# A change to a kernel

A Trainium2 kernel in Tile for eight cores. Each change is traced through the code before it is run; then its result is given, and at the end why.

## The inputs

From the reference program:

~~~python
kernel_name = 'mk_conv_preact_d1_conv_nhwc64_9be2af'
_drawn_inputs = setup_float32
def setup_float32(seed: int = 0):
    np.random.seed(seed)
    _w = jnp.asarray
    def _rec_inputs():
        import jax
        import jax.numpy as jnp
        _gk = jax.random.key(0)
        x = -0.0001246 + 0.9999 * jax.random.normal(jax.random.fold_in(_gk, 1), (8192, 9, 9, 64), jnp.float32)
        return x
    x = _rec_inputs()
    def _L0_conv_setup():
        import jax, jax.numpy as jnp
        import numpy as np
        WS, STRIDE, GRID, HW = (3, 2, 4, 9)
        HEADS, HEAD_DIM, DIM = (4, 16, 64)
        INNER = HEADS * HEAD_DIM
        BATCH = 8192
        _RI = (np.arange(GRID) * STRIDE)[:, None] + np.arange(WS)[None, :]
        _coords = np.array([[x, y] for x in range(WS) for y in range(WS)])
        _REL = _coords[None, :, :] - _coords[:, None, :] + (WS - 1)
        key = jax.random.key(0)
        ks = jax.random.split(key, 6)
        return {'x': jax.random.normal(ks[0], (BATCH, HW, HW, DIM), jnp.float32), 'w_qkv': jax.random.normal(ks[1], (3 * INNER, DIM), jnp.float32) * 0.05, 'pos_embedding': jax.random.normal(ks[2], (2 * WS - 1, 2 * WS - 1), jnp.float32), 'w1': jax.random.normal(ks[3], (DIM // 2, INNER), jnp.float32) * 0.05, 'b1': jnp.zeros((DIM // 2,), jnp.float32), 'ln_g': jnp.ones((DIM // 2,), jnp.float32), 'ln_b': jnp.zeros((DIM // 2,), jnp.float32), 'w2': jax.random.normal(ks[4], (DIM, DIM // 2), jnp.float32) * 0.05, 'b2': jnp.zeros((DIM,), jnp.float32)}
    _L0_conv_all = _L0_conv_setup()
    _L0_conv_in = {k: v for k, v in _L0_conv_all.items() if k in ('w_qkv', 'pos_embedding', 'w1', 'b1', 'ln_g', 'ln_b', 'w2', 'b2', )}
    del _L0_conv_all
    return {
        "x": x,
        "L0_conv_w_qkv": _L0_conv_in["w_qkv"],
        "L0_conv_pos_embedding": _L0_conv_in["pos_embedding"],
        "L0_conv_w1": _L0_conv_in["w1"],
        "L0_conv_b1": _L0_conv_in["b1"],
        "L0_conv_ln_g": _L0_conv_in["ln_g"],
        "L0_conv_ln_b": _L0_conv_in["ln_b"],
        "L0_conv_w2": _L0_conv_in["w2"],
        "L0_conv_b2": _L0_conv_in["b2"],
    }
def setup_float32(seed=0):
    import zlib
    import numpy as np
    out = dict(_drawn_inputs(seed))
    spreads = {'L0_conv_b1': (0.0, 0.1),
     'L0_conv_ln_g': (1.0, 0.2),
     'L0_conv_ln_b': (0.0, 0.442),
     'L0_conv_b2': (0.0, 0.1)}
    factors = {}
    for name, (base, spread) in spreads.items():
        noise = np.random.default_rng([zlib.crc32(name.encode()), seed]).standard_normal(out[name].shape)
        drawn = base * np.exp(spread * noise) if base else spread * noise
        out[name] = jnp.asarray(drawn.astype(out[name].dtype))
    for name, factor in factors.items():
        out[name] = (out[name] * factor).astype(out[name].dtype)
    return out
def setup_inputs():
    return {k: jnp.asarray(v).astype(jnp.bfloat16) for k, v in setup_float32(0).items()}
~~~

## The kernel

This version passes the check below.

~~~python
import numpy as np
import concourse.bass as bass
from concourse import mybir
from concourse.libnrt import PhysicalAddress
from concourse.replica_groups import get_dma_mask_from_physical, logical_to_physical_core_id
BF = mybir.dt.bfloat16
F32 = mybir.dt.float32
ACT = mybir.ActivationFunctionType
ALU = mybir.AluOpType
AX = mybir.AxisListType
NCORE = 8
T = 128
NT = 8
BLK = 32
SAFE_LO = 2.0 ** -40
SAFE_HI = 2.0 ** 60
BIAS_MAX = 40.0
def input_shard_spec():
    return {}
def _consts():
    c = {}
    c["ident"] = np.eye(128, dtype=np.float32)
    p = np.arange(128)
    sec, ch = p // 64, p % 64
    same = (ch[:, None] // 2 == ch[None, :] // 2).astype(np.float32)
    c["gsum0"] = same * (sec[:, None] == 0)
    c["gsum1"] = same
    blk = (p[:, None] // 32 == p[None, :] // 32).astype(np.float32)
    c["mean32"] = blk / 32.0
    c["cent32"] = np.eye(128, dtype=np.float32) - blk / 32.0
    z = np.zeros((108, 8, 32), np.float32)
    for m in range(8):
        for h in range(4):
            z[27 * h:27 * h + 27, m, 8 * h + m] = 1.0
    c["zden"] = z.reshape(108, 256)
    oh = np.zeros((25, 36, 27), np.float32)
    mk = np.zeros((27, 36), np.float32)
    for gx in range(4):
        for r in range(3):
            for s in range(3):
                col = gx * 9 + r * 3 + s
                for rj in range(3):
                    for sj in range(3):
                        j = rj * 9 + 2 * gx + sj
                        oh[(rj - r + 2) * 5 + (sj - s + 2), col, j] = 1.0
                        mk[j, col] = 1.0
    c["oneh"] = oh.reshape(25, 972)
    c["wmask"] = mk
    w = np.zeros((128, 9, 2, 2, 2, 2), np.float32)
    for q in range(128):
        hd = q % 64
        for i in range(9):
            rs = (64 * i + hd) % 9
            r, s = rs // 3, rs % 3
            for dr in range(2):
                for ds in range(2):
                    yp, xp = r - 2 * dr, s - 2 * ds
                    if yp in (0, 1) and xp in (0, 1) and not (dr == 0 and r == 2) and not (ds == 0 and s == 2):
                        w[q, i, dr, ds, yp, xp] = 1.0
    c["w1mask"] = w.reshape(128, 144)
    return c
class K:
    pass
def _setup(tc, nc, ins, k, pool, spool, pp, dpool):
    cn = _consts()
    def const(name):
        a = cn[name]
        d = nc.inline_tensor(a, name="cst_" + name)
        t = pool.tile(list(a.shape), BF, name="c_" + name)
        nc.gpsimd.dma_start(out=t[:], in_=d[:, :])
        return t
    k.ident = const("ident")
    k.gsum0 = const("gsum0")
    k.gsum1 = const("gsum1")
    k.mean32 = const("mean32")
    cent = const("cent32")
    k.zden = const("zden")
    oneh = const("oneh")
    wmask = const("wmask")
    w1mask = const("w1mask")
    wq, w1, w2 = ins["L0_conv_w_qkv"], ins["L0_conv_w1"], ins["L0_conv_w2"]
    wqs = pool.tile([64, 3, 64], BF, name="wqs")
    nc.sync.dma_start(out=wqs[:], in_=wq[:, :].rearrange("(t o) c -> o t c", t=3))
    k.wbd = []
    for t in range(3):
        pt = pp.tile([128, 2, 1024], BF, name="ptw", tag="g")
        nc.tensor.transpose(pt[0:64, 0, 0:64], wqs[:, t, :], k.ident[0:64, 0:64])
        nc.tensor.transpose(pt[64:128, 0, 0:64], wqs[:, t, :], k.ident[0:64, 0:64])
        wb = pool.tile([128, 128], BF, name=f"wbd{t}")
        nc.vector.memset(wb[:], 0.0)
        nc.vector.tensor_copy(out=wb[0:64, 0:64], in_=pt[0:64, 0, 0:64])
        nc.vector.tensor_copy(out=wb[64:128, 64:128], in_=pt[64:128, 0, 0:64])
        k.wbd.append(wb)
    w1s = pool.tile([32, 64], BF, name="w1s")
    nc.sync.dma_start(out=w1s[:], in_=w1[:, :])
    pw = pp.tile([128, 2, 512], F32, name="pw1", tag="g")
    nc.tensor.matmul(pw[0:64, 0, 0:32], lhsT=w1s[:], rhs=cent[0:32, 0:32], start=True, stop=True)
    w1r = pool.tile([64, 9, 32], BF, name="w1r")
    nc.vector.tensor_copy(out=w1r[:], in_=pw[0:64, 0:1, 0:32].to_broadcast([64, 9, 32]))
    dr = dpool.tile([576, 32], BF, name="w1rep")
    nc.sync.dma_start(out=dr[:, :].rearrange("(c r) o -> c r o", r=9), in_=w1r[:])
    gt = pool.tile([128, 9, 32], BF, name="w1gat")
    for hf in range(2):
        nc.sync.dma_start(out=gt[64 * hf:64 * hf + 64], in_=dr[:, :].rearrange("(i p) o -> p i o", p=64))
    k.w4 = pool.tile([128, 9, 16, 32], BF, name="w4")
    for i in range(9):
        nc.vector.tensor_tensor(
            out=k.w4[:, i], in0=gt[:, i:i + 1, :].to_broadcast([128, 16, 32]),
            in1=w1mask[:, 16 * i:16 * i + 16, None].to_broadcast([128, 16, 32]), op=ALU.mult)
    w2s = pool.tile([64, 32], BF, name="w2s")
    nc.sync.dma_start(out=w2s[:], in_=w2[:, :])
    k.w2bd = pool.tile([128, 256], BF, name="w2bd")
    nc.vector.memset(k.w2bd[:], 0.0)
    pt2 = pp.tile([128, 2, 1024], BF, name="ptw2", tag="g")
    for cl in range(4):
        nc.tensor.transpose(pt2[32 * cl:32 * cl + 32, 0, 0:64], w2s[:], k.ident[0:64, 0:64])
    for cl in range(4):
        nc.vector.tensor_copy(out=k.w2bd[32 * cl:32 * cl + 32, 64 * cl:64 * cl + 64], in_=pt2[32 * cl:32 * cl + 32, 0, 0:64])
    vb = pool.tile([128, 3], BF, name="vb")
    for j, nm in enumerate(("L0_conv_b1", "L0_conv_ln_g", "L0_conv_ln_b")):
        for cl in range(4):
            nc.scalar.dma_start(out=vb[32 * cl:32 * cl + 32, j:j + 1], in_=ins[nm][:].unsqueeze(1))
    pb = pp.tile([128, 2, 512], F32, name="pb", tag="g")
    nc.tensor.matmul(pb[:, 0, 0:1], lhsT=cent[:], rhs=vb[:, 0:1], start=True, stop=True)
    k.vec = pool.tile([128, 4], F32, name="vec")
    nc.vector.tensor_copy(out=k.vec[:, 0:1], in_=pb[:, 0, 0:1])
    nc.vector.tensor_copy(out=k.vec[:, 1:3], in_=vb[:, 1:3])
    nc.vector.memset(k.vec[:, 3:4], 1e-5)
    k.b1c, k.lng, k.lnb, k.eps = (k.vec[:, j:j + 1] for j in range(4))
    k.b2 = pool.tile([128, 64], BF, name="b2")
    nc.sync.dma_start(out=k.b2[:], in_=ins["L0_conv_b2"][:].unsqueeze(0).to_broadcast([128, 64]))
    pos = pool.tile([25, 1], BF, name="pos")
    nc.sync.dma_start(out=pos[:], in_=ins["L0_conv_pos_embedding"][:, :].rearrange("a b -> (a b)").unsqueeze(1))
    pe = pp.tile([128, 2, 512], F32, name="pe", tag="g")
    for col in range(36):
        nc.tensor.matmul(pe[0:27, 0, col:col + 1], lhsT=oneh[:, 27 * col:27 * col + 27],
                         rhs=pos[:], start=True, stop=True)
    k.biasv = pool.tile([27, 36], F32, name="biasv")
    nc.vector.tensor_copy(out=k.biasv[:], in_=pe[0:27, 0, 0:36])
    ef = pool.tile([27, 36], F32, name="ef")
    nc.scalar.activation(out=ef[:], in_=k.biasv[:], func=ACT.Exp)
    k.expb = pool.tile([108, 36], BF, name="expb")
    eb = pool.tile([27, 36], BF, name="eb")
    nc.vector.tensor_tensor(out=eb[:], in0=ef[:], in1=wmask[:], op=ALU.mult)
    for h in range(4):
        nc.sync.dma_start(out=k.expb[27 * h:27 * h + 27], in_=eb[:])
    k.safe = pool.tile([128, 144], F32, name="safe")
    nc.gpsimd.memset(k.safe[:], 1.0)
    k.kbd = []
    k.vbd = []
    for j in range(2):
        kb = pool.tile([128, 2, 2, 4, 27, 16], BF, name=f"kbd{j}")
        nc.gpsimd.memset(kb[:].rearrange("p m a b c d -> p (m a b c d)").bitcast(mybir.dt.uint32), 0)
        k.kbd.append(kb)
        vb_ = pool.tile([108, 2, 2, 64, 2, 16], BF, name=f"vbd{j}")
        nc.vector.memset(vb_[:].rearrange("p a b c d e -> p (a b c d e)").bitcast(mybir.dt.uint32), 0)
        k.vbd.append(vb_)
    k.blkno = 0
def _front(nc, k, xsrc):
    st = K()
    st.x = k.px.tile([T, 5184], BF, name="x")
    nc.sync.dma_start(out=st.x[:], in_=xsrc)
    xt = k.pxt.tile([128, 45, T], BF, name="xt")
    xv = st.x[:].rearrange("p (a c) -> p a c", c=64)
    for c0 in range(0, 45, 16):
        n = min(16, 45 - c0)
        pt = k.pg.tile([128, 2, 1024], BF, name="pt", tag="g")
        for j in range(n):
            q = c0 + j
            for s in range(2):
                nc.tensor.transpose(pt[64 * s:64 * s + 64, j // 8, (j % 8) * 128:(j % 8) * 128 + 128], xv[:, q + 36 * s, :], k.ident[:])
        nc.vector.tensor_copy(out=xt[:, c0:c0 + n, :], in_=pt[:].rearrange("p a b -> p (a b)")[:, 0:n * 128].rearrange("p (a b) -> p a b", b=128))
    yield st
    ps = k.pg.tile([128, 2, 512], F32, name="pstat", tag="g")
    for q in range(45):
        nc.tensor.matmul(ps[:, 0, 0:T], lhsT=(k.gsum0 if q < 9 else k.gsum1)[:], rhs=xt[:, q, :], start=(q == 0), stop=(q == 44))
    m = k.psm.tile([128, T], BF, name="m")
    nc.scalar.activation(out=m[:], in_=ps[:, 0, 0:T], func=ACT.Copy, scale=1.0 / 162.0)
    ps2 = k.pg.tile([128, 2, 512], F32, name="pstat2", tag="g")
    for c0 in range(0, 45, 9):
        nc.vector.tensor_tensor(out=xt[:, c0:c0 + 9], in0=xt[:, c0:c0 + 9], in1=m[:, None, :].to_broadcast([128, 9, T]), op=ALU.subtract)
        sq = k.psm.tile([128, 9, T], BF, name="sq")
        nc.gpsimd.tensor_tensor(out=sq[:], in0=xt[:, c0:c0 + 9], in1=xt[:, c0:c0 + 9], op=ALU.mult)
        for j in range(9):
            q = c0 + j
            nc.tensor.matmul(ps2[:, 0, 0:T], lhsT=(k.gsum0 if q < 9 else k.gsum1)[:], rhs=sq[:, j, :], start=(q == 0), stop=(q == 44))
    lv = k.psm.tile([128, T], F32, name="lv")
    nc.scalar.activation(out=lv[:], in_=ps2[:, 0, 0:T], func=ACT.Ln, scale=1.0 / 162.0, bias=k.eps)
    rs = k.psm.tile([128, T], BF, name="rs")
    nc.scalar.activation(out=rs[:], in_=lv[:], func=ACT.Exp, scale=-0.5)
    for c0 in range(0, 45, 15):
        nc.vector.tensor_tensor(out=xt[:, c0:c0 + 15], in0=xt[:, c0:c0 + 15], in1=rs[:, None, :].to_broadcast([128, 15, T]), op=ALU.mult)
    st.xn = xt
    yield st
    st.q = k.pq.tile([128, 45, T], BF, name="q")
    st.k = k.pk.tile([128, 2, 4, 45, 16], BF, name="k")
    for c0 in range(0, 45, 8):
        n = min(8, 45 - c0)
        for which in range(2):
            pt = k.pg.tile([128, 2, 512], F32, name="pqk", tag="g")
            for j in range(0, n, 4):
                w = min(4, n - j)
                nc.tensor.matmul(pt[:, j // 4, 0:w * 128], lhsT=k.wbd[which][:], rhs=xt[:, c0 + j:c0 + j + w, :], start=True, stop=True)
            src = pt[:].rearrange("p a b -> p (a b)")[:, 0:n * 128]
            if which == 0:
                nc.scalar.activation(out=st.q[:, c0:c0 + n, :], in_=src.rearrange("p (a b) -> p a b", b=128), func=ACT.Copy)
            else:
                nc.vector.tensor_copy(out=st.k[:].rearrange("p m b q i -> p q (m b) i")[:, c0:c0 + n], in_=src.rearrange("p (a b i) -> p a b i", b=8, i=16))
    nc.gpsimd.tensor_tensor(out=xv, in0=xv, in1=k.b2[:, None, :].to_broadcast([128, 81, 64]), op=ALU.add)
    st.g = k.pgl.tile([128, T, 25], BF, name="g")
    yield st
def _block_a(nc, k, st, b):
    bk = K()
    kbd, vbd = k.kbd[k.blkno % 2], k.vbd[k.blkno % 2]
    k.blkno += 1
    bk.vbd = vbd
    for h in range(4):
        for s in range(2):
            p0 = 64 * s + 16 * h
            for gyy in range(2):
                nc.sync.dma_start(out=kbd[p0:p0 + 16, :, gyy, h].rearrange("p m j n -> p m (j n)"),
                                  in_=st.k[p0:p0 + 16, :, b, 18 * gyy:18 * gyy + 27].rearrange("p m j n -> p m (j n)"))
    vs = k.pv.tile([90, 64, 2, 16], BF, name="vs")
    xp = st.xn[:].rearrange("p q (m i) -> p (q m) i", m=2)
    for n0 in range(0, 16, 8):
        pt = k.pg.tile([128, 2, 512], F32, name="pv", tag="g")
        for n in range(8):
            nc.tensor.matmul(pt[0:90, n // 4, (n % 4) * 128:(n % 4) * 128 + 128],
                             lhsT=xp[:, :, 16 * b + n0 + n], rhs=k.wbd[2][:], start=True, stop=True)
        nc.vector.tensor_copy(
            out=vs[:].rearrange("p f s n -> p n s f")[:, n0:n0 + 8],
            in_=pt[0:90].rearrange("p a (n s f) -> p (a n) s f", s=2, f=64))
    for gyy in range(2):
        for h in range(4):
            for im in range(2):
                s0 = 36 * gyy + im
                nc.sync.dma_start(
                    out=vbd[27 * h:27 * h + 27, im, gyy, 16 * h:16 * h + 16],
                    in_=vs[s0:s0 + 53:2, 16 * h:16 * h + 16])
    bk.p = k.pp_.tile([108, 16, 2, 144], BF, name="p")
    qv = st.q[:].rearrange("p (y x) i -> p y x i", x=9)
    for n0 in range(0, 16, 3):
        nn = min(3, 16 - n0)
        sp = k.ps.tile([128, 2, 512], F32, name="s", tag="s")
        for n in range(nn):
            for im in range(2):
                for s in range(2):
                    for gyy in range(2):
                        img = 64 * im + 16 * b + n0 + n
                        co = ((n * 2 + im) * 2 + gyy) * 36
                        y0 = 2 * gyy
                        base = qv[64 * s:64 * s + 64, y0:y0 + 3, :, img]
                        ap = [list(z) for z in base.ap]
                        rows, cols = ap[1], ap[2]
                        mvap = bass.AP(tensor=base.tensor, offset=base.offset,
                                       ap=[ap[0], [cols[0] * 2, 4], [rows[0], 3], [cols[0], 3]])
                        nc.tensor.matmul(sp[0:108, s, co:co + 36],
                                         lhsT=kbd[64 * s:64 * s + 64, im, gyy, :, :, n0 + n].rearrange("p h j -> p (h j)"),
                                         rhs=mvap, start=True, stop=True)
        pv = bk.p[:, n0:n0 + nn].rearrange("p n m (s f) -> p s (n m) f", s=2)
        nc.scalar.activation(out=pv, in_=sp[0:108, :, 0:nn * 144].rearrange("p s (a f) -> p s a f", f=72), func=ACT.Exp, scale=0.25)
        fl = bk.p[:, n0:n0 + nn].rearrange("p n m (u f) -> p (n m u) f", f=36)
        nc.vector.tensor_tensor(out=fl, in0=fl, in1=k.expb[:, None, :].to_broadcast([108, nn * 8, 36]), op=ALU.mult)
    pd = k.pg.tile([128, 2, 512], F32, name="pden", tag="g")
    for im in range(2):
        for n in range(16):
            ct = im * 2 + n // 8
            mm = n % 8
            nc.tensor.matmul(pd[32 * ct:32 * ct + 32, 0, 0:144], lhsT=k.zden[:, 32 * mm:32 * mm + 32], rhs=bk.p[:, n, im, :],
                             start=(mm == 0), stop=(mm == 7))
    den = k.psm.tile([128, 144], F32, name="den")
    nc.vector.tensor_copy(out=den[:], in_=pd[:, 0, 0:144])
    lg = k.psm.tile([128, 144], F32, name="lg")
    nc.scalar.activation(out=lg[:], in_=den[:], func=ACT.Ln)
    rec = k.psm.tile([128, 144], BF, name="rec")
    nc.scalar.activation(out=rec[:], in_=lg[:], func=ACT.Exp, scale=-1.0)
    sd = k.pd.tile([4, 4, 8, 144], BF, name="recd")
    nc.sync.dma_start(out=sd[:].rearrange("c h m f -> (c h m) f"), in_=rec[:])
    bk.rb = k.prb.tile([128, 16, 144], BF, name="rb")
    for im in range(2):
        for h in range(4):
            p0 = 64 * im + 16 * h
            nc.sync.dma_start(out=bk.rb[p0:p0 + 16].rearrange("p (a m) f -> p a (m f)", m=8),
                              in_=sd[2 * im:2 * im + 2, h].rearrange("a m f -> a (m f)").unsqueeze(0).to_broadcast([16, 2, 1152]))
    return bk
def _block_b(nc, k, st, bk, b):
    o = k.po.tile([128, 16, 144], BF, name="o")
    for n0 in range(0, 16, 6):
        nn = min(6, 16 - n0)
        pn = k.pg.tile([128, 2, 512], F32, name="pn", tag="g")
        for n in range(nn):
            for im in range(2):
                for gy in range(4):
                    co = (n % 3) * 144 + gy * 36
                    nc.tensor.matmul(pn[64 * im:64 * im + 64, n // 3, co:co + 36],
                                     lhsT=bk.vbd[:, im, gy % 2, :, gy // 2, n0 + n],
                                     rhs=bk.p[:, n0 + n, im, 36 * gy:36 * gy + 36], start=True, stop=True)
        if nn == 6:
            nc.vector.tensor_tensor(out=o[:, n0:n0 + 6].rearrange("p (a n) f -> p a (n f)", a=2), in0=pn[:, :, 0:432],
                                    in1=bk.rb[:, n0:n0 + 6].rearrange("p (a n) f -> p a (n f)", a=2), op=ALU.mult)
        else:
            for a in range((nn + 2) // 3):
                w = min(3, nn - 3 * a)
                nc.vector.tensor_tensor(out=o[:, n0 + 3 * a:n0 + 3 * a + w].rearrange("p n f -> p (n f)"), in0=pn[:, a, 0:144 * w],
                                        in1=bk.rb[:, n0 + 3 * a:n0 + 3 * a + w].rearrange("p n f -> p (n f)"), op=ALU.mult)
    ov = o[:].rearrange("p n (y x i) -> p n y x i", y=4, x=4)
    hp = k.pg.tile([128, 2, 512], F32, name="hp", tag="g")
    first = True
    for i in range(9):
        for dr in range(2):
            for ds in range(2):
                for im in range(2):
                    hv = hp[:, im, 0:400].rearrange("p (n y x) -> p n y x", y=5, x=5)
                    nc.tensor.matmul(hv[:, :, dr:dr + 4, ds:ds + 4],
                                     lhsT=k.w4[64 * im:64 * im + 64, i, 8 * dr + 4 * ds:8 * dr + 4 * ds + 4, :],
                                     rhs=ov[64 * im:64 * im + 64, :, :, :, i],
                                     start=(i == 0 and dr == 0 and ds == 0), stop=(i == 8 and dr == 1 and ds == 1),
                                     skip_group_check=True)
    hs = k.pln.tile([128, 2, 400], BF, name="hs")
    nc.scalar.activation(out=hs[:], in_=hp[:, :, 0:400], func=ACT.Square, bias=k.b1c)
    pv = k.pg.tile([128, 2, 512], F32, name="pvar", tag="g")
    for im in range(2):
        nc.tensor.matmul(pv[:, im, 0:400], lhsT=k.mean32[:], rhs=hs[:, im], start=True, stop=True)
    lv = k.pln.tile([128, 2, 400], F32, name="hlv")
    nc.scalar.activation(out=lv[:], in_=pv[:, :, 0:400], func=ACT.Ln, bias=k.eps)
    rs = k.pln.tile([128, 2, 400], BF, name="hrs")
    nc.scalar.activation(out=rs[:], in_=lv[:], func=ACT.Exp, scale=-0.5)
    gv = st.g[:].rearrange("p (m b n) e -> p m b (n e)", m=2, b=4)[:, :, b]
    nc.vector.scalar_tensor_tensor(out=gv, in0=hp[:, :, 0:400], scalar=k.b1c, in1=rs[:], op0=ALU.add, op1=ALU.mult)
def _tail(nc, k, st):
    gf = st.g[:].rearrange("p a b -> p (a b)")
    nc.scalar.activation(out=gf, in_=gf, func=ACT.Gelu, scale=k.lng, bias=k.lnb)
    xv = st.x[:].rearrange("p (y x c) -> p y x c", x=9, c=64)
    for ey in range(5):
        pt = k.pg.tile([128, 2, 512], F32, name="pw2", tag="g")
        pf = pt[:].rearrange("p a b -> p (a b)")
        for ex in range(4):
            nc.tensor.matmul(pf[:, 256 * ex:256 * ex + 256], lhsT=st.g[:, :, 5 * ey + ex], rhs=k.w2bd[:], start=True, stop=True)
        pe = pf.rearrange("p (x y f) -> p x y f", y=2, f=128)
        for yp in range(2):
            y = 2 * ey + yp
            if y > 8:
                continue
            dst = xv[:, y, 0:8].rearrange("p (a b) c -> p a (b c)", b=2)
            nc.vector.tensor_tensor(out=dst, in0=pe[:, :, yp], in1=dst, op=ALU.add)
    pt = k.pg.tile([128, 2, 512], F32, name="pw2", tag="g")
    for ey in range(5):
        nc.tensor.matmul(pt[:].rearrange("p a b -> p (a b)")[:, 128 * ey:128 * ey + (128 if ey < 4 else 64)].rearrange("p (a b) -> p a b", b=64),
                         lhsT=st.g[:, :, 5 * ey + 4], rhs=k.w2bd[:].rearrange("p (y x c) -> p y x c", y=2, x=2)[:, 0:(2 if ey < 4 else 1), 0, :], start=True, stop=True)
    nd = pt[:].rearrange("p a b -> p (a b)")
    dst = xv[:, 0:8, 8, :]
    nc.vector.tensor_tensor(out=dst, in0=nd[:, 0:512].rearrange("p (a b) -> p a b", b=64), in1=dst, op=ALU.add)
    nc.vector.tensor_tensor(out=xv[:, 8, 8, :], in0=nd[:, 512:576], in1=xv[:, 8, 8, :], op=ALU.add)
def _pools(tc, es, k):
    def sb(name, bufs):
        return es.enter_context(tc.sbuf_pool(name=name, bufs=bufs))
    k.pc = sb("pc", 1)
    k.px = sb("px", 2)
    k.pxt = sb("pxt", 2)
    k.pq = sb("pq", 1)
    k.pk = sb("pk", 1)
    k.pv = sb("pv", 2)
    k.pp_ = sb("pp", 2)
    k.prb = sb("prb", 2)
    k.po = sb("po", 1)
    k.pgl = sb("pgl", 1)
    k.pln = sb("pln", 1)
    k.psm = sb("psm", 2)
    k.ps = es.enter_context(tc.psum_pool(name="ps", bufs=2))
    k.pg = es.enter_context(tc.psum_pool(name="pg", bufs=2))
    k.pd = es.enter_context(tc.tile_pool(name="pd", bufs=4, space=bass.MemoryType.DRAM))
def main_loop(tc, nc, k, xsrc, emit, nt):
    sts = {}
    def front(t):
        for s in _front(nc, k, xsrc(t)):
            sts[t] = s
            yield
    for _ in front(0):
        pass
    for t in range(nt):
        fr = front(t + 1) if t + 1 < nt else iter(())
        st = sts[t]
        prev = None
        for b in range(4):
            bk = _block_a(nc, k, st, b)
            if prev is not None:
                _block_b(nc, k, st, prev, b - 1)
            prev = bk
            if b < 3:
                next(fr, None)
        _block_b(nc, k, st, prev, 3)
        _tail(nc, k, st)
        emit(t, st.x)
CHUNKS = ((0, 2), (2, 4), (4, 6), (6, 7), (7, 8))
def _chip_root(arm):
    rank = arm.logical % NCORE
    phys = logical_to_physical_core_id(arm.logical - rank, arm.node_id_4)
    pa = PhysicalAddress.from_phys(phys, node_id=arm.node_id_4)
    return rank, pa, get_dma_mask_from_physical(arm.pa.phys, phys)
def _mask_of(arm, rank):
    src = logical_to_physical_core_id(arm.logical - arm.logical % NCORE + rank, arm.node_id_4)
    dst = logical_to_physical_core_id(arm.logical - arm.logical % NCORE, arm.node_id_4)
    return get_dma_mask_from_physical(src, dst)
def _exchange(tc, nc, cc, j, obuf, recv, outf, last):
    for arm in tc.SwitchCoreId([mybir.EngineType.Pool]):
        rank, pa, mask = _chip_root(arm)
        if rank:
            if True:
                a, e = CHUNKS[j]
                cc.remote_dma(recv[j][rank - 1], obuf[j][:], remote_sem=cc.sems[j], pid=pa.pnc,
                              routing_id=pa.rid, dma_engine_mask=mask)
        else:
            if j == 0:
                cc.wait_entry_barrier(synchronizes=[recv[0][:]])
            for c in ([j - 1] if j else []) + ([j] if last else []):
                a, e = CHUNKS[c]
                inc = sum(bin(_mask_of(arm, r)).count("1") for r in range(1, NCORE))
                cc.wait_inc(cc.sems[c], inc, acquire=[recv[c][:]])
                for r in range(1, NCORE):
                    nc.gpsimd.dma_start(out=outf[r * NT * T + a * T:r * NT * T + e * T, :], in_=recv[c][r - 1])
def kernel(tc, ins, outs):
    from contextlib import ExitStack
    nc = tc.nc
    pid = nc.sync.partition_id()
    k = K()
    with ExitStack() as es, nc.allow_low_precision(reason="bf16 storage"):
        _pools(tc, es, k)
        x2 = ins["x"][:, :, :, :].rearrange("b h w c -> b (h w c)")
        outf = outs[0][:, :, :, :].rearrange("b h w c -> b (h w c)")
        pdr = es.enter_context(tc.tile_pool(name="pdr", bufs=1, space=bass.MemoryType.DRAM))
        obuf = [pdr.tile([(e - a) * T, 5184], BF, name=f"obuf{j}") for j, (a, e) in enumerate(CHUNKS)]
        recv = [pdr.tile([NCORE - 1, (e - a) * T, 5184], BF, name=f"recv{j}") for j, (a, e) in enumerate(CHUNKS)]
        cc = es.enter_context(tc.collective(replica_groups=[list(range(NCORE))], shared_outs=[r[:] for r in recv], sems=len(CHUNKS)))
        _setup(tc, nc, ins, k, k.pc, None, k.pg, k.pd)
        def xsrc(t):
            return x2[bass.ds(pid * (NT * T) + t * T, T), :]
        def emit(t, xt):
            j = [c for c, (a, e) in enumerate(CHUNKS) if a <= t < e][0]
            a, e = CHUNKS[j]
            nc.sync.dma_start(out=outf[t * T:t * T + T, :], in_=xt[:])
            nc.sync.dma_start(out=obuf[j][(t - a) * T:(t - a) * T + T, :], in_=xt[:])
            if t == e - 1:
                _exchange(tc, nc, cc, j, obuf, recv, outf, e == NT)
        main_loop(tc, nc, k, xsrc, emit, NT)
def bench_kernel(tc, ins, outs):
    from contextlib import ExitStack
    nc = tc.nc
    k = K()
    with ExitStack() as es, nc.allow_low_precision(reason="bf16 storage"):
        _pools(tc, es, k)
        _setup(tc, nc, ins, k, k.pc, None, k.pg, k.pd)
        x2 = ins["x"][:, :, :, :].rearrange("b h w c -> b (h w c)")
        outf = outs[0][:, :, :, :].rearrange("b h w c -> b (h w c)")
        main_loop(tc, nc, k, lambda t: x2[t * T:t * T + T, :], lambda t, xt: nc.sync.dma_start(out=outf[t * T:t * T + T, :], in_=xt[:]), NT)
~~~

## The check

Each version is built for the chip and then run in the instruction-level simulator with its race detector on. The run must end, and the outputs must be finite and agree with the reference within bounds. A version can fail by a data race, a semaphore race, a deadlock, NaN or inf, wrong values, a read of memory that it has not written, or a refusal by the build. The simulator fills memory that was never written with NaN and refuses most reads of bytes that still belong to an earlier tile. Tile gives a tile its slot at its first write; tiles of one tag take their slots in the order in which the code first writes them, while other ready work may be reordered; a deadlock over slots is found when the kernel is built.

## Change 1, to the kernel above

~~~diff
--- before.py
+++ after.py
@@ -28,11 +28,11 @@
     blk = (p[:, None] // 32 == p[None, :] // 32).astype(np.float32)
     c["mean32"] = blk / 32.0
     c["cent32"] = np.eye(128, dtype=np.float32) - blk / 32.0
-    z = np.zeros((108, 8, 32), np.float32)
-    for m in range(8):
+    z = np.zeros((108, 16, 64), np.float32)
+    for m in range(16):
         for h in range(4):
-            z[27 * h:27 * h + 27, m, 8 * h + m] = 1.0
-    c["zden"] = z.reshape(108, 256)
+            z[27 * h:27 * h + 27, m, 16 * h + m] = 1.0
+    c["zden"] = z.reshape(108, 1024)
     oh = np.zeros((25, 36, 27), np.float32)
     mk = np.zeros((27, 36), np.float32)
     for gx in range(4):
@@ -148,19 +148,25 @@
     nc.gpsimd.memset(k.safe[:], 1.0)
     k.kbd = []
     k.vbd = []
+    k.xt = []
     for j in range(2):
-        kb = pool.tile([128, 2, 2, 4, 27, 16], BF, name=f"kbd{j}")
-        nc.gpsimd.memset(kb[:].rearrange("p m a b c d -> p (m a b c d)").bitcast(mybir.dt.uint32), 0)
+        kb = pool.tile([128, 216 * 32 + 640], BF, name=f"kbd{j}")
+        nc.gpsimd.memset(kb[:].bitcast(mybir.dt.uint32), 0)
         k.kbd.append(kb)
-        vb_ = pool.tile([108, 2, 2, 64, 2, 16], BF, name=f"vbd{j}")
-        nc.vector.memset(vb_[:].rearrange("p a b c d e -> p (a b c d e)").bitcast(mybir.dt.uint32), 0)
+        vb_ = pool.tile([108, 2, 2, 4, 2, 64, 4], BF, name=f"vbd{j}")
+        nc.vector.memset(vb_[:].rearrange("p a b c d e f -> p (a b c d e f)").bitcast(mybir.dt.uint32), 0)
         k.vbd.append(vb_)
+        x_ = pool.tile([128, 64, T], BF, name=f"xt{j}")
+        nc.gpsimd.memset(x_[:, 45:64].rearrange("p a b -> p (a b)").bitcast(mybir.dt.uint32), 0)
+        k.xt.append(x_)
+    nc.scalar.preload_act_table_set("natural_log_exp_and_others")
     k.blkno = 0
-def _front(nc, k, xsrc):
+def _front(nc, k, t, xsrc):
     st = K()
     st.x = k.px.tile([T, 5184], BF, name="x")
     nc.sync.dma_start(out=st.x[:], in_=xsrc)
-    xt = k.pxt.tile([128, 45, T], BF, name="xt")
+    xt = k.xt[t % 2]
+    st.xn = xt
     xv = st.x[:].rearrange("p (a c) -> p a c", c=64)
     for c0 in range(0, 45, 16):
         n = min(16, 45 - c0)
@@ -176,77 +182,87 @@
         nc.tensor.matmul(ps[:, 0, 0:T], lhsT=(k.gsum0 if q < 9 else k.gsum1)[:], rhs=xt[:, q, :], start=(q == 0), stop=(q == 44))
     m = k.psm.tile([128, T], BF, name="m")
     nc.scalar.activation(out=m[:], in_=ps[:, 0, 0:T], func=ACT.Copy, scale=1.0 / 162.0)
-    ps2 = k.pg.tile([128, 2, 512], F32, name="pstat2", tag="g")
     for c0 in range(0, 45, 9):
         nc.vector.tensor_tensor(out=xt[:, c0:c0 + 9], in0=xt[:, c0:c0 + 9], in1=m[:, None, :].to_broadcast([128, 9, T]), op=ALU.subtract)
         sq = k.psm.tile([128, 9, T], BF, name="sq")
         nc.gpsimd.tensor_tensor(out=sq[:], in0=xt[:, c0:c0 + 9], in1=xt[:, c0:c0 + 9], op=ALU.mult)
         for j in range(9):
             q = c0 + j
-            nc.tensor.matmul(ps2[:, 0, 0:T], lhsT=(k.gsum0 if q < 9 else k.gsum1)[:], rhs=sq[:, j, :], start=(q == 0), stop=(q == 44))
+            nc.tensor.matmul(ps[:, 1, 0:T], lhsT=(k.gsum0 if q < 9 else k.gsum1)[:], rhs=sq[:, j, :], start=(q == 0), stop=(q == 44))
+    yield st
     lv = k.psm.tile([128, T], F32, name="lv")
-    nc.scalar.activation(out=lv[:], in_=ps2[:, 0, 0:T], func=ACT.Ln, scale=1.0 / 162.0, bias=k.eps)
+    nc.scalar.activation(out=lv[:], in_=ps[:, 1, 0:T], func=ACT.Ln, scale=1.0 / 162.0, bias=k.eps)
     rs = k.psm.tile([128, T], BF, name="rs")
     nc.scalar.activation(out=rs[:], in_=lv[:], func=ACT.Exp, scale=-0.5)
     for c0 in range(0, 45, 15):
         nc.vector.tensor_tensor(out=xt[:, c0:c0 + 15], in0=xt[:, c0:c0 + 15], in1=rs[:, None, :].to_broadcast([128, 15, T]), op=ALU.mult)
-    st.xn = xt
-    yield st
-    st.q = k.pq.tile([128, 45, T], BF, name="q")
-    st.k = k.pk.tile([128, 2, 4, 45, 16], BF, name="k")
-    for c0 in range(0, 45, 8):
-        n = min(8, 45 - c0)
-        for which in range(2):
-            pt = k.pg.tile([128, 2, 512], F32, name="pqk", tag="g")
-            for j in range(0, n, 4):
-                w = min(4, n - j)
-                nc.tensor.matmul(pt[:, j // 4, 0:w * 128], lhsT=k.wbd[which][:], rhs=xt[:, c0 + j:c0 + j + w, :], start=True, stop=True)
-            src = pt[:].rearrange("p a b -> p (a b)")[:, 0:n * 128]
-            if which == 0:
-                nc.scalar.activation(out=st.q[:, c0:c0 + n, :], in_=src.rearrange("p (a b) -> p a b", b=128), func=ACT.Copy)
-            else:
-                nc.vector.tensor_copy(out=st.k[:].rearrange("p m b q i -> p q (m b) i")[:, c0:c0 + n], in_=src.rearrange("p (a b i) -> p a b i", b=8, i=16))
     nc.gpsimd.tensor_tensor(out=xv, in0=xv, in1=k.b2[:, None, :].to_broadcast([128, 81, 64]), op=ALU.add)
     st.g = k.pgl.tile([128, T, 25], BF, name="g")
     yield st
-def _block_a(nc, k, st, b):
+def _qk(nc, k, st, b):
     bk = K()
-    kbd, vbd = k.kbd[k.blkno % 2], k.vbd[k.blkno % 2]
+    bk.q = k.pq.tile([128, 45, 32], BF, name="q")
+    kk = k.pk.tile([128, 45, 32], BF, name="k")
+    bk.kbd = k.kbd[k.blkno % 2]
+    bk.vbd = k.vbd[k.blkno % 2]
     k.blkno += 1
-    bk.vbd = vbd
+    xb = st.xn[:, 0:45].rearrange("p q (m b n) -> p q m b n", m=2, b=4)[:, :, :, b]
+    def mm(pt, bank, which, c0):
+        nc.tensor.matmul(pt[:, bank, 0:480].rearrange("p (q m n) -> p q m n", m=2, n=16), lhsT=k.wbd[which][:],
+                         rhs=xb[:, c0:c0 + 15], start=True, stop=True)
+    pq = k.pg.tile([128, 2, 512], F32, name="pq", tag="g")
+    mm(pq, 0, 0, 0)
+    mm(pq, 1, 0, 15)
+    nc.scalar.activation(out=bk.q[:, 0:30].rearrange("p (a q) i -> p a (q i)", a=2), in_=pq[:, :, 0:480], func=ACT.Copy)
+    pk = k.pg.tile([128, 2, 512], F32, name="pk", tag="g")
+    mm(pk, 0, 1, 0)
+    mm(pk, 1, 1, 15)
+    nc.vector.tensor_copy(out=kk[:, 0:30].rearrange("p (a q) i -> p a (q i)", a=2), in_=pk[:, :, 0:480])
+    pr = k.pg.tile([128, 2, 512], F32, name="pr", tag="g")
+    mm(pr, 0, 1, 30)
+    mm(pr, 1, 0, 30)
+    nc.vector.tensor_copy(out=kk[:, 30:45].rearrange("p q i -> p (q i)"), in_=pr[:, 0, 0:480])
+    nc.scalar.activation(out=bk.q[:, 30:45].rearrange("p q i -> p (q i)"), in_=pr[:, 1, 0:480], func=ACT.Copy)
+    kd = bk.kbd[:, 0:216 * 32].rearrange("p (g h f) -> p g h f", g=2, h=4)
+    kf = kk[:].rearrange("p q i -> p (q i)")
     for h in range(4):
         for s in range(2):
             p0 = 64 * s + 16 * h
-            for gyy in range(2):
-                nc.sync.dma_start(out=kbd[p0:p0 + 16, :, gyy, h].rearrange("p m j n -> p m (j n)"),
-                                  in_=st.k[p0:p0 + 16, :, b, 18 * gyy:18 * gyy + 27].rearrange("p m j n -> p m (j n)"))
-    vs = k.pv.tile([90, 64, 2, 16], BF, name="vs")
+            src = kf[p0:p0 + 16, 0:864]
+            src = bass.AP(tensor=src.tensor, offset=src.offset, ap=[list(src.ap[0]), [576, 2], [1, 864]])
+            nc.sync.dma_start(out=kd[p0:p0 + 16, :, h], in_=src)
+    return bk
+def _v(nc, k, st, bk, b):
+    vs = k.pv.tile([90, 4, 2, 64, 4], BF, name="vs")
     xp = st.xn[:].rearrange("p q (m i) -> p (q m) i", m=2)
     for n0 in range(0, 16, 8):
         pt = k.pg.tile([128, 2, 512], F32, name="pv", tag="g")
         for n in range(8):
-            nc.tensor.matmul(pt[0:90, n // 4, (n % 4) * 128:(n % 4) * 128 + 128],
+            nc.tensor.matmul(pt[:, n // 4].rearrange("p (s c f) -> p s c f", s=2, c=4)[:, :, n % 4],
                              lhsT=xp[:, :, 16 * b + n0 + n], rhs=k.wbd[2][:], start=True, stop=True)
+        a0 = n0 // 4
         nc.vector.tensor_copy(
-            out=vs[:].rearrange("p f s n -> p n s f")[:, n0:n0 + 8],
-            in_=pt[0:90].rearrange("p a (n s f) -> p (a n) s f", s=2, f=64))
+            out=vs[:, a0:a0 + 2].rearrange("p a s f c -> p (a s) c f"),
+            in_=pt[0:90].rearrange("p a (s c f) -> p (a s) c f", s=2, c=4))
     for gyy in range(2):
         for h in range(4):
             for im in range(2):
                 s0 = 36 * gyy + im
                 nc.sync.dma_start(
-                    out=vbd[27 * h:27 * h + 27, im, gyy, 16 * h:16 * h + 16],
-                    in_=vs[s0:s0 + 53:2, 16 * h:16 * h + 16])
+                    out=bk.vbd[27 * h:27 * h + 27, im, gyy].rearrange("p a s f c -> p (a s) (f c)")[:, :, 64 * h:64 * h + 64],
+                    in_=vs[s0:s0 + 53:2].rearrange("p a s f c -> p (a s) (f c)")[:, :, 64 * h:64 * h + 64])
+def _scores(nc, k, bk, b):
+    kbd = bk.kbd
     bk.p = k.pp_.tile([108, 16, 2, 144], BF, name="p")
-    qv = st.q[:].rearrange("p (y x) i -> p y x i", x=9)
+    qv = bk.q[:].rearrange("p (y x) i -> p y x i", x=9)
     for n0 in range(0, 16, 3):
         nn = min(3, 16 - n0)
         sp = k.ps.tile([128, 2, 512], F32, name="s", tag="s")
         for n in range(nn):
             for im in range(2):
-                for s in range(2):
-                    for gyy in range(2):
-                        img = 64 * im + 16 * b + n0 + n
+                for gyy in range(2):
+                    for s in range(2):
+                        img = 16 * im + n0 + n
                         co = ((n * 2 + im) * 2 + gyy) * 36
                         y0 = 2 * gyy
                         base = qv[64 * s:64 * s + 64, y0:y0 + 3, :, img]
@@ -254,46 +270,37 @@
                         rows, cols = ap[1], ap[2]
                         mvap = bass.AP(tensor=base.tensor, offset=base.offset,
                                        ap=[ap[0], [cols[0] * 2, 4], [rows[0], 3], [cols[0], 3]])
-                        nc.tensor.matmul(sp[0:108, s, co:co + 36],
-                                         lhsT=kbd[64 * s:64 * s + 64, im, gyy, :, :, n0 + n].rearrange("p h j -> p (h j)"),
+                        k0 = gyy * 108 * 32 + img
+                        nc.tensor.matmul(sp[:, s, co:co + 36], lhsT=kbd[64 * s:64 * s + 64, k0:k0 + 127 * 32 + 1:32],
                                          rhs=mvap, start=True, stop=True)
         pv = bk.p[:, n0:n0 + nn].rearrange("p n m (s f) -> p s (n m) f", s=2)
         nc.scalar.activation(out=pv, in_=sp[0:108, :, 0:nn * 144].rearrange("p s (a f) -> p s a f", f=72), func=ACT.Exp, scale=0.25)
         fl = bk.p[:, n0:n0 + nn].rearrange("p n m (u f) -> p (n m u) f", f=36)
         nc.vector.tensor_tensor(out=fl, in0=fl, in1=k.expb[:, None, :].to_broadcast([108, nn * 8, 36]), op=ALU.mult)
     pd = k.pg.tile([128, 2, 512], F32, name="pden", tag="g")
-    for im in range(2):
-        for n in range(16):
-            ct = im * 2 + n // 8
-            mm = n % 8
-            nc.tensor.matmul(pd[32 * ct:32 * ct + 32, 0, 0:144], lhsT=k.zden[:, 32 * mm:32 * mm + 32], rhs=bk.p[:, n, im, :],
-                             start=(mm == 0), stop=(mm == 7))
+    for n in range(16):
+        for im in range(2):
+            nc.tensor.matmul(pd[64 * im:64 * im + 64, 0, 0:144], lhsT=k.zden[:, 64 * n:64 * n + 64], rhs=bk.p[:, n, im, :],
+                             start=(n == 0), stop=(n == 15))
     den = k.psm.tile([128, 144], F32, name="den")
-    nc.vector.tensor_copy(out=den[:], in_=pd[:, 0, 0:144])
-    lg = k.psm.tile([128, 144], F32, name="lg")
-    nc.scalar.activation(out=lg[:], in_=den[:], func=ACT.Ln)
+    nc.scalar.activation(out=den[:], in_=pd[:, 0, 0:144], func=ACT.Ln)
     rec = k.psm.tile([128, 144], BF, name="rec")
-    nc.scalar.activation(out=rec[:], in_=lg[:], func=ACT.Exp, scale=-1.0)
-    sd = k.pd.tile([4, 4, 8, 144], BF, name="recd")
-    nc.sync.dma_start(out=sd[:].rearrange("c h m f -> (c h m) f"), in_=rec[:])
+    nc.scalar.activation(out=rec[:], in_=den[:], func=ACT.Exp, scale=-1.0)
+    sd = k.pd.tile([8, 16 * 144], BF, name="recd")
+    nc.sync.dma_start(out=sd[:].rearrange("c (n f) -> (c n) f", f=144), in_=rec[:])
     bk.rb = k.prb.tile([128, 16, 144], BF, name="rb")
-    for im in range(2):
-        for h in range(4):
-            p0 = 64 * im + 16 * h
-            nc.sync.dma_start(out=bk.rb[p0:p0 + 16].rearrange("p (a m) f -> p a (m f)", m=8),
-                              in_=sd[2 * im:2 * im + 2, h].rearrange("a m f -> a (m f)").unsqueeze(0).to_broadcast([16, 2, 1152]))
-    return bk
-def _block_b(nc, k, st, bk, b):
+    nc.sync.dma_start(out=bk.rb[:].rearrange("p n f -> p (n f)"), in_=sd[:].unsqueeze(1).to_broadcast([8, 16, 2304]))
+def _mix(nc, k, st, bk, b):
     o = k.po.tile([128, 16, 144], BF, name="o")
     for n0 in range(0, 16, 6):
         nn = min(6, 16 - n0)
         pn = k.pg.tile([128, 2, 512], F32, name="pn", tag="g")
         for n in range(nn):
-            for im in range(2):
-                for gy in range(4):
+            for gy in range(4):
+                for im in range(2):
                     co = (n % 3) * 144 + gy * 36
                     nc.tensor.matmul(pn[64 * im:64 * im + 64, n // 3, co:co + 36],
-                                     lhsT=bk.vbd[:, im, gy % 2, :, gy // 2, n0 + n],
+                                     lhsT=bk.vbd[:, im, gy % 2, (n0 + n) // 4, gy // 2, :, (n0 + n) % 4],
                                      rhs=bk.p[:, n0 + n, im, 36 * gy:36 * gy + 36], start=True, stop=True)
         if nn == 6:
             nc.vector.tensor_tensor(out=o[:, n0:n0 + 6].rearrange("p (a n) f -> p a (n f)", a=2), in0=pn[:, :, 0:432],
@@ -305,7 +312,6 @@
                                         in1=bk.rb[:, n0 + 3 * a:n0 + 3 * a + w].rearrange("p n f -> p (n f)"), op=ALU.mult)
     ov = o[:].rearrange("p n (y x i) -> p n y x i", y=4, x=4)
     hp = k.pg.tile([128, 2, 512], F32, name="hp", tag="g")
-    first = True
     for i in range(9):
         for dr in range(2):
             for ds in range(2):
@@ -318,18 +324,21 @@
                                      skip_group_check=True)
     hs = k.pln.tile([128, 2, 400], BF, name="hs")
     nc.scalar.activation(out=hs[:], in_=hp[:, :, 0:400], func=ACT.Square, bias=k.b1c)
+    hc = k.pln.tile([128, 2, 400], BF, name="hc")
+    nc.vector.tensor_scalar(out=hc[:], in0=hp[:, :, 0:400], scalar1=k.b1c, scalar2=None, op0=ALU.add)
     pv = k.pg.tile([128, 2, 512], F32, name="pvar", tag="g")
     for im in range(2):
         nc.tensor.matmul(pv[:, im, 0:400], lhsT=k.mean32[:], rhs=hs[:, im], start=True, stop=True)
-    lv = k.pln.tile([128, 2, 400], F32, name="hlv")
-    nc.scalar.activation(out=lv[:], in_=pv[:, :, 0:400], func=ACT.Ln, bias=k.eps)
+    nc.scalar.activation(out=pv[:, :, 0:400], in_=pv[:, :, 0:400], func=ACT.Ln, bias=k.eps)
     rs = k.pln.tile([128, 2, 400], BF, name="hrs")
-    nc.scalar.activation(out=rs[:], in_=lv[:], func=ACT.Exp, scale=-0.5)
+    nc.scalar.activation(out=rs[:], in_=pv[:, :, 0:400], func=ACT.Exp, scale=-0.5)
     gv = st.g[:].rearrange("p (m b n) e -> p m b (n e)", m=2, b=4)[:, :, b]
-    nc.vector.scalar_tensor_tensor(out=gv, in0=hp[:, :, 0:400], scalar=k.b1c, in1=rs[:], op0=ALU.add, op1=ALU.mult)
-def _tail(nc, k, st):
+    nc.gpsimd.tensor_tensor(out=gv, in0=hc[:], in1=rs[:], op=ALU.mult)
+def _tail(tc, nc, k, st):
     gf = st.g[:].rearrange("p a b -> p (a b)")
-    nc.scalar.activation(out=gf, in_=gf, func=ACT.Gelu, scale=k.lng, bias=k.lnb)
+    ge = nc.scalar.activation(out=gf, in_=gf, func=ACT.Gelu, scale=k.lng, bias=k.lnb)
+    with tc.issue_after(ge.ins if hasattr(ge, "ins") else ge):
+        nc.scalar.preload_act_table_set("natural_log_exp_and_others")
     xv = st.x[:].rearrange("p (y x c) -> p y x c", x=9, c=64)
     for ey in range(5):
         pt = k.pg.tile([128, 2, 512], F32, name="pw2", tag="g")
@@ -356,10 +365,10 @@
         return es.enter_context(tc.sbuf_pool(name=name, bufs=bufs))
     k.pc = sb("pc", 1)
     k.px = sb("px", 2)
-    k.pxt = sb("pxt", 2)
-    k.pq = sb("pq", 1)
-    k.pk = sb("pk", 1)
-    k.pv = sb("pv", 2)
+    k.pxt = None
+    k.pq = sb("pq", 2)
+    k.pk = sb("pk", 2)
+    k.pv = sb("pv", 1)
     k.pp_ = sb("pp", 2)
     k.prb = sb("prb", 2)
     k.po = sb("po", 1)
@@ -372,25 +381,32 @@
 def main_loop(tc, nc, k, xsrc, emit, nt):
     sts = {}
     def front(t):
-        for s in _front(nc, k, xsrc(t)):
+        for s in _front(nc, k, t, xsrc(t)):
             sts[t] = s
             yield
     for _ in front(0):
         pass
-    for t in range(nt):
-        fr = front(t + 1) if t + 1 < nt else iter(())
-        st = sts[t]
-        prev = None
-        for b in range(4):
-            bk = _block_a(nc, k, st, b)
-            if prev is not None:
-                _block_b(nc, k, st, prev, b - 1)
-            prev = bk
+    nb = 4 * nt
+    bks = {0: _qk(nc, k, sts[0], 0)}
+    fr = iter(())
+    for B in range(nb + 1):
+        t, b = divmod(B, 4)
+        if B < nb:
+            _v(nc, k, sts[t], bks[B], b)
+            if B + 1 < nb:
+                bks[B + 1] = _qk(nc, k, sts[(B + 1) // 4], (B + 1) % 4)
+            _scores(nc, k, bks[B], b)
+        if B:
+            tp, bp = divmod(B - 1, 4)
+            _mix(nc, k, sts[tp], bks[B - 1], bp)
+            if bp == 3:
+                _tail(tc, nc, k, sts[tp])
+                emit(tp, sts[tp].x)
+        if B < nb:
+            if b == 0 and t + 1 < nt:
+                fr = front(t + 1)
             if b < 3:
                 next(fr, None)
-        _block_b(nc, k, st, prev, 3)
-        _tail(nc, k, st)
-        emit(t, st.x)
 CHUNKS = ((0, 2), (2, 4), (4, 6), (6, 7), (7, 8))
 def _chip_root(arm):
     rank = arm.logical % NCORE
~~~

### Trace

1. Hunks in order.
 - `zden`: [108, 16·64], selector column `16*h + m`.
 - `_setup`: `kbd` flat [128, 7552]; `vbd` [108,2,2,4,2,64,4]; persistent `k.xt` [128,64,T] with planes 45..63 zeroed; a table preload.
 - `_front`: takes `t`, uses `k.xt[t % 2]`, folds `ps2` into bank 1 of `ps`, moves a `yield`, drops q and k.
 - `_qk`: new, per-block q/k in three tag "g" tiles; DMAs to `kbd`.
 - `_v`: M=128, new `vs` layout.
 - `_scores`: M=128 strided lhsT; `pden` in two 64-row groups; `rb` in one DMA.
 - `_mix`: loop swap, new `vbd` index, `hc`, in-place Ln in PSUM, GpSimd product.
 - `_tail`: preload after Gelu. `_pools`: buffer counts. `main_loop`: new pipeline.

2. Space. Per partition, `xt` grows 2·4864 = 9728 bytes, `kbd` 2560, `zden` 1536. `q` and `k` each fall from 11520 to 2·2880 = 5760, and `vs` loses one 4096-byte buffer. `hlv` (3200) gives way to `hc` (1600), and `lg` goes. The total shrinks. PSUM keeps 2·2 + 2·2 = 8 banks.

3. Does the strided `kbd` read leave the tile? `k0 = gyy * 108 * 32 + img`; the largest is 3456 + 31 = 3487, so the slice ends at 3487 + 4064 + 1 = 7552, exactly the width. For gyy=0, columns 108..127 fall in the gyy=1 region; for gyy=1 they fall in the 640 zeroed pad elements. Both are finite through the memset, and their results land in `sp` rows 108..127, while the Exp reads `sp[0:108]`. In bounds.

4. `kbd` contents. `kk` column is 32q + 16m + n. The source steps [576,2],[1,864]: 576 = 18·32, 864 = 27·32, ending at 1440 = 45·32. The destination `kd[p0:p0 + 16, :, h]` is [16,2,864], equal in shape. Reading at 3456g + 864h + 32j + 16im + n gives the wanted key; other heads' rows stay zero. q uses the same column `16 * im + n0 + n`, and `xb` picks image 64m + 16b + n, as the old `img` did.

5. Do `_qk` tiles contain unwritten columns? `pq`, `pk` and `pr` fill 0:480 in each bank, and every reader takes 0:480. Planes 0..29 and 30..44 cover 45. Each matmul has 480 fp32 columns, within one bank.

6. `_v`: `xp` is [128,(q m)=128, 64], so lhsT has 128 columns; those of planes 45..63 are the zeros. Output `[:, :, n % 4]` is [128,2,64] with s step 256. Four n fill all 512 columns, and the copy reads 0:90. n0=0 writes a 0..1, n0=8 writes a 2..3. The DMA into `vbd` moves [27,8,64] at (f c) offset 64h, that is f = 16h. `_mix` reads `(n0 + n) // 4, gy // 2, :, (n0 + n) % 4`, which agrees.

7. `pden`: can two accumulation groups clear each other? im=0 writes partitions 0..63 and im=1 writes 64..127 of one bank. The Trainium skill (PSUM) states that a start clears bits only in the quadrants it writes, so the groups are independent. Row 64im + 16h + n is set by column 16h + n. In `sd` that is row 4im + h, column (n f); partition 16(4im + h) + d of `rb` receives it. Correct.

8. That DMA pairs `rb` as [128, 2304] with a source of [8,16,2304]. Counts agree (128·2304) and element order agrees. Would the build refuse differing shapes? The printed lines hold no such check on `dma_start`, and the Trainium skill does not say. This remains a risk without a demonstrated fault. The destination takes partitions through dim 0 only.

9. Row tiles in `_scores`: s=0 and s=1 now alternate. They write banks 0 and 1 of `sp` respectively, so different row tiles never share a bank. In `_mix` the `pn` matmuls have K=108, which spans the rows, and there im selects disjoint partition halves, hence column tiles.

10. Does `ps` held across a `yield` deadlock tag "g"? It is first written in stage 2 (end of B=4t+1) and last read by `lv` in stage 3 (end of B=4t+2). Through block 4t+2 one slot remains. `pv` twice, `pq`, `pk`, `pr`, `pden` and three `pn` are each drained before the next is written. `hp` is read by `hs` and by `hc`, both before `pvar`'s first write and neither needing `pvar`; the old final read of `hp`, which needed `rs`, is gone. So `pvar` obtains the slot `hp` frees. In stage 3 `lv` needs only `ps` itself. One free slot suffices. In `ps`, bank 0 is read by `m` while sums go to bank 1.

11. Other slots. At trip B the order is `_v(B)`, `_qk(B+1)`, `_scores(B)`, `_mix(B-1)`. `q` has B and B+1 alive: two buffers. `p` and `rb` have B-1 and B: two. `vs` is freed by its DMAs, which wait on `vbd[B%2]` last read in `_mix(B-2)`, written earlier in code. `kbd[(B+1)%2]` was last read by `_scores(B-1)`. No cycle appears.

12. Pipeline ends. B=0: `_qk` for block 0 precedes the loop; front(1) starts. B=3: `_qk` takes `sts[1]`, whose stage 3 ran at the end of B=2. B=4: `_mix` block 3, tail and emit of tile 0, then front(2) loads `x` into the slot of tile 0, already emitted, and writes `xt[0]`, whose last readers came at B=3. B=31 skips `_qk`; B=32 does `_mix` 31 and tail 7. `st.g` has one slot: tile t+1 first writes it in `_mix` at B=4t+5, after tail t at B=4t+4.

13. Operands. Ln in place on fp32 `pv` is a legal ScalarE PSUM access; `den` likewise reads PSUM. `hc` by VectorE takes one PSUM input. GpSimd's `gv` product reads `hc` and `rs`, both SBUF. `gv` is [128,2,400], as `hc`. `hc` adds one bf16 rounding before a product rounded to bf16 anyway.

14. Preload: the ScalarE page puts exp and ln in the named set; Gelu's table lies elsewhere and the preload is queued behind it by `issue_after`. It touches no tile.

15. Weighing: no fault on values, order or space was established. The riskiest new access is the strided `kbd` read, closed by `216 * 32 + 640` with its full memset; the `rb` DMA shape is the remaining doubt. A pass is expected.

Verdict before the run: it passes the check (chance of passing: 75 in 100).

### Result

The version passed the check.

## Why change 1 passed

A near version deadlocked:

~~~text
concourse.bass_interp.DeadlockException: Deadlock detected!
Tile x_2418 (needed by I-2419, InstDMACopy from kernel.py::167) is waiting for a slot of tag 'x' (without tag= or offset=, a tile's tag is its name) of pool 'px' (bufs=2); all of that tag's slots are held by x_313, x_551.
If the tiles on a line above must be live at the same time, raise bufs= for their tag or give some of them another tag.
Core 0, ins I-2421, InstMatmult from kernel.py::177 deadlocked waiting for instruction I-2419, InstDMACopy from kernel.py::167 to complete in instruction I-2421
[cut]
~~~

From that version to this one:

~~~diff
--- before.py
+++ after.py
@@ -393,8 +393,4 @@
         t, b = divmod(B, 4)
         if B < nb:
-            if b == 0 and t + 1 < nt:
-                fr = front(t + 1)
-            if b < 3:
-                next(fr, None)
             _v(nc, k, sts[t], bks[B], b)
             if B + 1 < nb:
@@ -407,4 +403,9 @@
                 _tail(tc, nc, k, sts[tp])
                 emit(tp, sts[tp].x)
+        if B < nb:
+            if b == 0 and t + 1 < nt:
+                fr = front(t + 1)
+            if b < 3:
+                next(fr, None)
 CHUNKS = ((0, 2), (2, 4), (4, 6), (6, 7), (7, 8))
 def _chip_root(arm):
~~~

The change keeps `px` at two buffers but runs `_mix` one block behind `_scores` across the tile border too, so tile t's last `_mix`, its `_tail` and its `emit` move into trip B = 4(t+1). At B=4 tiles 0 and 1 hold both slots of tag `x`. Tile 2's `x` is first written by the DMA at the head of `_front`, so that DMA needs `emit(0)` to have released tile 0.

In this version `fr = front(t + 1)` and `next(fr, None)` stand at the bottom of the trip, after `_mix(nc, k, sts[tp], bks[B - 1], bp)`, `_tail` and `emit`. The slot is then already due for release.

The near version called them before `_v`. Its message names the `x_2418` DMA waiting while `x_313` and `x_551` hold both slots (likely tiles 0 and 1), and I-2421, an InstMatmult (likely a `_front` transpose), waiting on that DMA I-2419. The transposes' `pt` and the `pn` of `_mix` share tag `g`, whose tiles are first written in code order, so `_mix` of block 3 stood behind the blocked transposes. Tile 0's release needed that `_mix`: a cycle. The deciding rule, slot at first write and code order within a tag, is Tile's; the message confirms the held slots.

On a chip. No chip run of this version is shown, and a pass in the simulator leaves that open.

The trace in hindsight. The forecast was right. Step 12 decided it: "front(2) loads `x` into the slot of tile 0, already emitted" is exactly the order that the near version lacked. Step 10 correctly closed the neighbouring danger, `ps` held across a `yield` with one `g` slot left. Step 15 named the `kbd` read as the riskiest access, while the near version broke on `px`. Step 8 left the `rb` DMA shape open because the printed lines show no shape check; the passing build and run settle that for the checker. Step 14 rested on the preload's name and on `issue_after` for its order; the run shows only that it was accepted.

To carry over. When software pipelining delays the last use of a tile past the point where the next one is prefetched, compare the prefetch's first write with the release of the oldest slot in code order, counting tiles live under that tag against `bufs`.
